# A change to a kernel

A Trainium2 kernel in Tile for eight cores. Each change is traced through the code before it is run; then its result is given, and at the end why.

## The inputs

From the reference program:

~~~python
kernel_name = 'mk_macaron_d1_jaxref_r8_b7d470'
_drawn_inputs = setup_float32
def setup_float32(seed: int=0):
    np.random.seed(seed)
    _w = jnp.asarray
    def _L0_attn_setup():
        import jax, jax.numpy as jnp
        import numpy as np
        B, T, C = (4, 512, 128)
        H = 16
        D = C // H
        W_SCALE = 0.02
        key = jax.random.key(0)
        ks = jax.random.split(key, 9)
        inp = {'x': jax.random.normal(ks[0], (B, T, C), dtype=jnp.float32)}
        for i, nm in enumerate(['q', 'k', 'v', 'o']):
            inp[f'W{nm}'] = jax.random.normal(ks[1 + i], (C, C), dtype=jnp.float32) * W_SCALE
            inp[f'b{nm}'] = jnp.zeros((C,), dtype=jnp.float32)
        return inp
    _L0_attn_in = _L0_attn_setup()
    def _L0_ffn_setup():
        import jax, jax.numpy as jnp
        import numpy as np
        E = 8
        K = 2
        CAP_FACTOR = 1.0
        key = jax.random.key(0)
        k0, k1, k2, k3 = jax.random.split(key, 4)
        B, S, M, H = (4, 256, 128, 512)
        x = jax.random.normal(k0, (B, S, M), jnp.float32)
        wg = jax.random.normal(k1, (M, E), jnp.float32) * 0.02
        w1 = jax.random.normal(k2, (E, M, H), jnp.float32) * 0.02
        b1 = jnp.zeros((E, H), jnp.float32)
        w2 = jax.random.normal(k3, (E, H, M), jnp.float32) * 0.02
        b2 = jnp.zeros((E, M), jnp.float32)
        return {'x': x, 'wg': wg, 'w1': w1, 'b1': b1, 'w2': w2, 'b2': b2}
    _L0_ffn_in = _L0_ffn_setup()
    _d = {'L0_attn_x': _L0_attn_in['x'], 'L0_attn_Wq': _L0_attn_in['Wq'], 'L0_attn_bq': _L0_attn_in['bq'], 'L0_attn_Wk': _L0_attn_in['Wk'], 'L0_attn_bk': _L0_attn_in['bk'], 'L0_attn_Wv': _L0_attn_in['Wv'], 'L0_attn_bv': _L0_attn_in['bv'], 'L0_attn_Wo': _L0_attn_in['Wo'], 'L0_attn_bo': _L0_attn_in['bo'], 'L0_ffn_wg': _L0_ffn_in['wg'], 'L0_ffn_w1': _L0_ffn_in['w1'], 'L0_ffn_b1': _L0_ffn_in['b1'], 'L0_ffn_w2': _L0_ffn_in['w2'], 'L0_ffn_b2': _L0_ffn_in['b2']}
    _x0 = _d['L0_attn_x']
    _d['L0_attn_x'] = jax.random.normal(jax.random.fold_in(jax.random.key(0), 1), (8, 512, 128), dtype=_x0.dtype)
    del _x0
    return _d
def setup_float32(seed=0):
    import zlib
    import numpy as np
    out = dict(_drawn_inputs(seed))
    spreads = {'L0_attn_bq': (0.0, 2.0),
     'L0_attn_bk': (0.0, 2.0),
     'L0_attn_bv': (0.0, 0.369),
     'L0_attn_bo': (0.0, 0.1),
     'L0_ffn_b1': (0.0, 0.381),
     'L0_ffn_b2': (0.0, 0.1)}
    factors = {'L0_attn_Wq': 37.826, 'L0_attn_Wk': 23.844, 'L0_attn_Wv': 8.0}
    for name, (base, spread) in spreads.items():
        noise = np.random.default_rng([zlib.crc32(name.encode()), seed]).standard_normal(out[name].shape)
        drawn = base * np.exp(spread * noise) if base else spread * noise
        out[name] = jnp.asarray(drawn.astype(out[name].dtype))
    for name, factor in factors.items():
        out[name] = (out[name] * factor).astype(out[name].dtype)
    return out
def setup_inputs():
    return {k: jnp.asarray(v).astype(jnp.bfloat16) for k, v in setup_float32(0).items()}
~~~

## The kernel

This version passes the check below.

~~~python
import ml_dtypes
import numpy as np
import concourse.bass as bass
from concourse import mybir
from concourse.kernels.custom_comms.mesh import tile_mesh_allgather_device
BF = mybir.dt.bfloat16
F32 = mybir.dt.float32
ALU = mybir.AluOpType
ACTF = mybir.ActivationFunctionType
AX = mybir.AxisListType
GROUPS = [list(range(8))]
CAP = 1024.0
def input_shard_spec():
    return {"L0_attn_x": (("core_a", "core_b", "hbm"), None, None)}
def bc(ap, axis, n):
    a = ap.unsqueeze(axis)
    shape = list(a.shape)
    shape[axis] = n
    return a.to_broadcast(shape)
def kernel(tc, ins, outs):
    nc = tc.nc
    x, out = ins["L0_attn_x"], outs[0]
    p = np.arange(128)
    ident = np.eye(128)
    lstr = (p[:, None] < p[None, :]).astype(np.float64)
    blk16 = ((p[:, None] // 8) == np.arange(16)[None, :]).astype(np.float64)
    bmask = ((p[:, None] // 8) == (p[None, :] // 8)).astype(np.float64)
    fold = np.eye(128)
    fold[127, :] = -1.0
    fold[:, 127] = 0.0
    ctab = nc.inline_tensor(
        np.concatenate([ident, fold, lstr, bmask, blk16], 1).astype(ml_dtypes.bfloat16), name="ctab"
    )
    lt = np.zeros((8, 8, 128), np.float32)
    for me in range(8):
        lt[me, :me, :] = 1.0
    ltab = nc.inline_tensor(lt.astype(ml_dtypes.bfloat16), name="ltab")
    with (
        tc.sbuf_pool(name="const", bufs=1) as cp,
        tc.sbuf_pool(name="work", bufs=1) as wp,
        tc.sbuf_pool(name="hp", bufs=5) as hp,
        tc.sbuf_pool(name="prp", bufs=4) as prp,
        tc.psum_pool(name="pu", bufs=4) as pu,
        tc.psum_pool(name="py", bufs=2) as py,
        tc.psum_pool(name="pm", bufs=2) as pm,
    ):
        x_bf = cp.tile([128, 4, 128], BF, name="x_bf")
        xr = x[:, :, :].rearrange("b (p j) c -> p (b j) c", p=128)
        ct = cp.tile([128, 528], BF, name="ct")
        wg = cp.tile([128, 8], BF, name="wg")
        w1r = cp.tile([128, 8, 512], BF, name="w1r")
        w1 = cp.tile([128, 8, 512], BF, name="w1")
        w2 = cp.tile([128, 8, 4, 128], BF, name="w2")
        wraw = cp.tile([128, 4, 128], BF, name="wraw")
        w1v = ins["L0_ffn_w1"][:, :, :].rearrange("e c h -> c e h")
        w2v = ins["L0_ffn_w2"][:, :, :].rearrange("e (p k) c -> p e k c", k=4)
        nc.sync.dma_start(out=x_bf[:, 0:2, :], in_=xr[:, 0:2, :])
        nc.scalar.dma_start(out=x_bf[:, 2:4, :], in_=xr[:, 2:4, :])
        nc.sync.dma_start(out=ct[:], in_=ctab[:, :])
        nc.scalar.dma_start(out=wg[:], in_=ins["L0_ffn_wg"][:, :])
        nc.scalar.preload_act_table_set("natural_log_exp_and_others")
        for e in (slice(0, 1), slice(1, 2), slice(2, 4), slice(4, 6), slice(6, 8)):
            nc.sync.dma_start(out=w1r[:, e, :], in_=w1v[:, e, :])
        idn, fld, lst, bm, b16 = ct[:, 0:128], ct[:, 128:256], ct[:, 256:384], ct[:, 384:512], ct[:, 512:528]
        pid = nc.gpsimd.partition_id()
        lme = cp.tile([8, 128], BF, name="lme")
        nc.gpsimd.dma_start(out=lme[:], in_=ltab[bass.ds(pid, 1), :, :].rearrange("o r p -> (o r) p"))
        b2s = cp.tile([8, 128], BF, name="b2s")
        nc.sync.dma_start(out=w1[127:128, :, :], in_=ins["L0_ffn_b1"][:, :].unsqueeze(0))
        nc.sync.dma_start(out=b2s[:], in_=ins["L0_ffn_b2"][:, :])
        nc.sync.dma_start(out=w2[:, 0:2, :, :], in_=w2v[:, 0:2, :, :])
        bkv = cp.tile([2, 256], BF, name="bkv")
        nc.gpsimd.memset(bkv[:, 0:128], 1.0)
        nc.gpsimd.memset(bkv[:, 128:256], 0.0)
        bq2 = cp.tile([2, 128], BF, name="bq2")
        nc.gpsimd.memset(bq2[:], 1.0)
        bo = cp.tile([1, 128], BF, name="bo")
        hold = cp.tile([1, 32], BF, name="hold")
        def late_loads(cnt):
            nc.sync.dma_start(out=hold[:], in_=cnt)
            nc.sync.dma_start(out=w2[:, 2:4, :, :], in_=w2v[:, 2:4, :, :])
            nc.sync.dma_start(out=w2[:, 4:8, :, :], in_=w2v[:, 4:8, :, :])
            for i, n in enumerate("qkvo"):
                nc.sync.dma_start(out=wraw[:, i, :], in_=ins["L0_attn_W" + n][:, :])
            nc.sync.dma_start(out=bkv[0:1, 0:128], in_=ins["L0_attn_bk"][:].unsqueeze(0))
            nc.sync.dma_start(out=bkv[0:1, 128:256], in_=ins["L0_attn_bv"][:].unsqueeze(0))
            nc.sync.dma_start(out=bq2[0:1, :], in_=ins["L0_attn_bq"][:].unsqueeze(0))
            nc.sync.dma_start(out=bo[:], in_=ins["L0_attn_bo"][:].unsqueeze(0))
        junk = cp.tile([128, 512], BF, name="junk")
        nc.vector.memset(junk[:], 1.0)
        one2 = cp.tile([2, 512], BF, name="one2")
        nc.vector.memset(one2[:], 1.0)
        onec = cp.tile([128, 1], BF, name="onec")
        nc.vector.memset(onec[:], 1.0)
        one8 = cp.tile([8, 128], BF, name="one8")
        nc.vector.memset(one8[:], 1.0)
        epsr = cp.tile([1, 8], BF, name="epsr")
        for e in range(8):
            nc.vector.memset(epsr[:, e : e + 1], -1e-7 * e)
        e127 = cp.tile([1, 128], BF, name="e127")
        nc.vector.memset(e127[:], 0.0)
        nc.vector.memset(e127[:, 127:128], 1.0)
        epst = cp.tile([128, 1], F32, name="epst")
        nc.vector.memset(epst[:], 1e-5)
        neg1 = cp.tile([128, 1], F32, name="neg1")
        nc.vector.memset(neg1[:], -1.0)
        H0, H1 = slice(0, 2), slice(2, 4)
        xnf = []
        for i in range(2):
            t = wp.tile([128, 4, 128], BF, name="xnf%d" % i)
            nc.gpsimd.memset(t[:, :, 127:128], 1.0)
            xnf.append(t)
        class Norm:
            def __init__(self, xin, xn, tg, ncol):
                self.xin, self.xn, self.tg, self.ncol = xin, xn, tg, ncol
                self.st = wp.tile([128, 4, 6], F32, name="st" + tg)
                self.mv = wp.tile([128, 4, 2], F32, name="mv" + tg)
                self.lg = wp.tile([128, 4], F32, name="lg" + tg)
                self.rs = wp.tile([128, 4], F32, name="rs" + tg)
                self.xt = wp.tile([128, 4, 128], BF, name="xt" + tg)
            def stats(self, js):
                for j in range(js.start, js.stop):
                    nc.vector.bn_stats(self.st[:, j, :], self.xin[:, j, :])
                for j in range(js.start, js.stop):
                    nc.vector.bn_aggr(self.mv[:, j, :], self.st[:, j, :])
                nc.scalar.activation(self.lg[:, js], self.mv[:, js, 1], ACTF.Ln, bias=epst[:])
                nc.scalar.activation(self.rs[:, js], self.lg[:, js], ACTF.Exp, scale=-0.5)
            def normalise(self, js, pool=False):
                for j in range(js.start, js.stop):
                    eng = nc.gpsimd if pool and j == js.stop - 1 else nc.vector
                    eng.tensor_scalar(
                        self.xn[:, j, 0 : self.ncol], self.xin[:, j, 0 : self.ncol],
                        self.mv[:, j, 0:1], self.rs[:, j : j + 1], ALU.subtract, ALU.mult,
                    )
            def transpose(self, js, on_act=False):
                n = js.stop - js.start
                tp = pm.tile([128, n, 128], BF, name="tp", tag="m")
                for j in range(js.start, js.stop):
                    nc.tensor.transpose(tp[:, j - js.start, :], self.xn[:, j, :], idn)
                if on_act:
                    nc.scalar.activation(self.xt[:, js, :], tp[:], ACTF.Copy)
                else:
                    nc.vector.tensor_copy(self.xt[:, js, :], tp[:])
            def apply(self, js, on_act=False):
                self.normalise(js)
                self.transpose(js, on_act)
        class Ffn:
            def __init__(self, xin, nrm, tg, res, dve_relu):
                self.xin, self.xt, self.tg, self.res = xin, nrm.xt, tg, res
                self.w1k = w1[:].rearrange("c e (p k) -> c e k p", k=4)
                self.hs = {}
                self.first = []
                self.dve_relu = dve_relu
                self.ys = {}
                self.mx = wp.tile([128, 4, 8], F32, name="mx" + tg)
                self.acc = wp.tile([128, 4, 128], F32, name="acc" + tg)
                self.lps = None
            def logits(self, js):
                if self.lps is None:
                    self.lps = pm.tile([128, 4, 8], F32, name="lps" + self.tg, tag="m")
                for j in range(js.start, js.stop):
                    nc.tensor.matmul(self.lps[:, j, :], lhsT=self.xt[:, j, :], rhs=wgf[:, 0:8], start=True, stop=False)
                    nc.tensor.matmul(self.lps[:, j, :], lhsT=self.xt[:, j, :], rhs=wgf[:, 8:16], start=False, stop=True)
                for j in range(js.start, js.stop):
                    nc.vector.max(self.mx[:, j, :], self.lps[:, j, :])
            def counts(self):
                tg, mx = self.tg, self.mx
                M = wp.tile([128, 4, 2, 8], BF, name="M" + tg)
                self.M = M
                nc.vector.tensor_tensor(M[:], bc(self.lps[:], 2, 2), bc(mx[:, :, 0:2], 3, 8), ALU.is_equal)
                Mf = M[:].rearrange("p j k e -> p j (k e)")
                self.Mf = Mf
                cps = pm.tile([1, 2, 16], F32, name="cps", tag="m")
                for i in range(2):
                    nc.tensor.matmul(cps[:], lhsT=onec[:], rhs=Mf[:, 2 * i : 2 * i + 2, :], start=(i == 0), stop=(i == 1))
                cnt = wp.tile([1, 32], BF, name="cnt" + tg)
                nc.vector.tensor_copy(cnt[:], cps[:].rearrange("p i f -> p (i f)"))
                every = wp.tile([8, 32], BF, name="every" + tg)
                self.every, self.cnt = every, cnt
                with tc.collective(replica_groups=GROUPS, shared_outs=[every[:]], sems=1) as cc:
                    (recv,) = cc.sems
                    inc = cc.remote_dma_broadcast_einops(
                        every[:], cnt[:], remote_sem=recv, repeat="R p f -> S (R p) f"
                    )
                    cc.wait_inc(recv, inc, acquire=[every[:]])
            def ratio(self):
                tg, mx = self.tg, self.mx
                self.d = wp.tile([128, 4], F32, name="d" + tg)
                self.ex = wp.tile([128, 4], F32, name="ex" + tg)
                nc.vector.tensor_tensor(self.d[:], mx[:, :, 1], mx[:, :, 0], ALU.subtract)
                nc.scalar.activation(self.ex[:], self.d[:], ACTF.Exp)
            def weights(self):
                tg, d, ex = self.tg, self.d, self.ex
                g = wp.tile([128, 4, 2], F32, name="g" + tg)
                nc.vector.tensor_scalar(d[:], ex[:], 1.0, 2.0, ALU.add, ALU.mult)
                nc.vector.reciprocal(g[:, :, 0], d[:])
                nc.vector.tensor_tensor(g[:, :, 1], g[:, :, 0], ex[:], ALU.mult)
                self.MG = wp.tile([128, 4, 2, 8], F32, name="MG" + tg)
                nc.vector.tensor_tensor(self.MG[:], self.M[:], bc(g[:], 3, 8), ALU.mult)
            def positions(self):
                Mf = self.Mf
                self.pos = pm.tile([128, 4, 16], F32, name="pos", tag="m")
                for j in range(4):
                    nc.tensor.matmul(self.pos[:], lhsT=lst, rhs=bc(Mf[:, j, :], 1, 4), start=(j == 0), stop=False)
                for j in range(3):
                    nc.tensor.matmul(self.pos[:, j + 1 : 4, :], lhsT=idn, rhs=bc(Mf[:, j, :], 1, 3 - j), start=False, stop=False)
            def gates(self):
                tg, every, pos = self.tg, self.every, self.pos
                for i in range(2):
                    nc.tensor.matmul(pos[:], lhsT=lme[:], rhs=bc(every[:, 16 * i : 16 * i + 16], 1, 4), start=False, stop=False)
                    nc.tensor.matmul(
                        pos[:, :, 8:16], lhsT=one8[:], rhs=bc(every[:, 16 * i : 16 * i + 8], 1, 4), start=False, stop=(i == 1)
                    )
                V = wp.tile([128, 4, 16], F32, name="V" + tg)
                nc.vector.scalar_tensor_tensor(
                    V[:], pos[:], CAP, self.MG[:].rearrange("p j k e -> p j (k e)"), ALU.is_lt, ALU.mult
                )
                self.G = wp.tile([128, 4, 8], F32, name="G" + tg)
                nc.vector.tensor_tensor(self.G[:], V[:, :, 0:8], V[:, :, 8:16], ALU.add)
                self.Gb = wp.tile([128, 4, 8], BF, name="Gb" + tg)
                nc.vector.tensor_tensor(self.Gb[:], V[:, :, 0:8], V[:, :, 8:16], ALU.add)
            def bias2a(self):
                gtp = pm.tile([8, 4, 128], F32, name="gtp", tag="m")
                for j in range(4):
                    nc.tensor.matmul(gtp[:, j, :], lhsT=self.Gb[:, j, :], rhs=idn, start=True, stop=True)
                self.gt = wp.tile([8, 4, 128], BF, name="gt" + self.tg)
                nc.scalar.activation(self.gt[:], gtp[:], ACTF.Copy)
            def bias2b(self):
                bps = pm.tile([128, 4, 128], F32, name="bps", tag="m")
                for j in range(4):
                    nc.tensor.matmul(bps[:, j, :], lhsT=self.gt[:, j, :], rhs=b2s[:], start=True, stop=True)
                nc.vector.tensor_tensor(self.acc[:], bps[:], self.xin[:], ALU.add)
            def up(self, u):
                hf, e = u // 8, u % 8
                h = hp.tile([128, 4, 256], BF, name="h", tag="h")
                self.hs[u] = h
                rhs = self.xt[:, 2 * hf : 2 * hf + 2, :].rearrange("c j t -> c (j t)")
                for a in range(2):
                    ps = pu.tile([128, 2, 256], F32, name="ups", tag="u")
                    for k in range(2):
                        nc.tensor.matmul(ps[:, k, :], lhsT=self.w1k[:, e, 2 * a + k, :], rhs=rhs, start=True, stop=True)
                    if a == 1 and u in self.dve_relu:
                        nc.vector.tensor_scalar(h[:, 2:4, :], ps[:], 0.0, None, ALU.max)
                    else:
                        nc.scalar.activation(h[:, 2 * a : 2 * a + 2, :], ps[:], ACTF.Relu)
            def down(self, u):
                hf, e = u // 8, u % 8
                y = py.tile([128, 2, 128], F32, name="y", tag="y")
                self.ys[u] = y
                for j in range(2):
                    for k in range(4):
                        nc.tensor.matmul(
                            y[:, j, :], lhsT=self.hs[u][:, k, 128 * j : 128 * j + 128], rhs=w2[:, e, k, :],
                            start=(k == 0), stop=(k == 3),
                        )
            def combine(self, u):
                hf, e = u // 8, u % 8
                js = slice(2 * hf, 2 * hf + 2)
                y = self.ys[u]
                if e >= (6 if hf == 0 else 5):
                    for i in range(2):
                        j = 2 * hf + i
                        nc.vector.scalar_tensor_tensor(
                            (self.res if e == 7 else self.acc)[:, j, :], y[:, i, :], self.G[:, j, e : e + 1],
                            self.acc[:, j, :], ALU.mult, ALU.add,
                        )
                else:
                    pr = prp.tile([128, 2, 128], F32, name="pr", tag="pr")
                    nc.vector.tensor_tensor(pr[:], y[:], bc(self.G[:, js, e], 2, 128), ALU.mult)
                    if u <= 1:
                        self.first.append(pr)
                    else:
                        self.gather(js, pr)
            def gather(self, js, pr):
                nc.gpsimd.tensor_tensor(self.acc[:, js, :], self.acc[:, js, :], pr[:], ALU.add)
            def run(self, hook):
                for u in range(16):
                    if u != 0:
                        self.up(u)
                    hook(u, 0)
                    if u == 0:
                        self.weights()
                        self.positions()
                    if u == 1:
                        self.gates()
                    if u >= 2:
                        self.down(u - 2)
                        if u == 4:
                            self.bias2b()
                            for pr in self.first:
                                self.gather(H0, pr)
                        self.combine(u - 2)
                    if u == 2:
                        self.bias2a()
                    hook(u, 1)
                for u in (14, 15):
                    if u == 15:
                        hook(u, 2)
                    self.down(u)
                    self.combine(u)
        ENG = {mybir.EngineType.SP, mybir.EngineType.PE, mybir.EngineType.Activation, mybir.EngineType.DVE}
        with tc.manual_schedule(engines=ENG):
            def keep_warm(n):
                warm = py.tile([128, 512], F32, name="warm", tag="y")
                for i in range(n):
                    nc.tensor.matmul(warm[:], lhsT=junk[:, 0:128], rhs=junk[:], start=True, stop=True)
            def tick_over(n):
                warm = py.tile([128, 512], F32, name="warm", tag="y")
                for i in range(n):
                    nc.tensor.matmul(warm[:, 0:128], lhsT=junk[:, 0:128], rhs=junk[:, 0:128], start=True, stop=True)
            keep_warm(6)
            n1 = Norm(x_bf, xnf[0], "1", 127)
            n1.stats(H0)
            n1.stats(H1)
            wgp = pm.tile([128, 8], F32, name="wgp", tag="m")
            nc.tensor.matmul(wgp[:], lhsT=e127[:], rhs=epsr[:], start=True, stop=False)
            nc.tensor.matmul(wgp[:], lhsT=fld, rhs=wg[:], start=False, stop=True)
            tick_over(4)
            wgf = cp.tile([128, 16], BF, name="wgf")
            x1 = wp.tile([128, 4, 128], F32, name="x1")
            f1 = Ffn(x_bf, n1, "1", x1, (8, 10, 12, 14, 15))
            def fold_w1(e, on_act):
                wps = pm.tile([128, 512], F32, name="wps", tag="m")
                nc.tensor.matmul(wps[:], lhsT=fld, rhs=w1r[:, e, :], start=True, stop=True)
                if on_act:
                    nc.scalar.activation(w1[0:127, e, :], wps[0:127, :], ACTF.Copy)
                else:
                    nc.vector.tensor_copy(w1[0:127, e, :], wps[0:127, :])
            n1.normalise(H0)
            n1.normalise(H1)
            nc.vector.tensor_copy(wgf[:, 0:8], wgp[:])
            nc.vector.tensor_tensor(wgf[:, 8:16], wgp[:], wgf[:, 0:8], ALU.subtract)
            n1.transpose(H0, True)
            tick_over(3)
            fold_w1(0, True)
            n1.transpose(H1)
            tick_over(4)
            f1.logits(H0)
            fold_w1(1, True)
            f1.logits(H1)
            f1.ratio()
            f1.up(0)
            f1.counts()
            late_loads(f1.cnt[:])
            tick_over(6)
            def fold_rest(u):
                if u <= 5:
                    fold_w1(u + 2, False)
            xn2 = wp.tile([128, 4, 128], BF, name="xn2")
            n2 = Norm(x1, xn2, "2", 128)
            xt2 = n2.xt
            fq = wp.tile([128, 512], BF, name="fq")
            eq = wp.tile([128, 512], F32, name="eq")
            rq = wp.tile([128, 512], F32, name="rq")
            fk = wp.tile([128, 4, 128], BF, name="fk")
            ek = wp.tile([128, 4, 128], F32, name="ek")
            rk = wp.tile([128, 4, 128], F32, name="rk")
            vv = wp.tile([128, 4, 144], BF, name="vv")
            nc.gpsimd.memset(vv[:, :, 128:144], 1.0)
            wt = cp.tile([128, 4, 128], BF, name="wt")
            def prep_attn():
                wps = pm.tile([128, 4, 128], BF, name="wtp", tag="m")
                for i in range(4):
                    nc.tensor.transpose(wps[:, i, :], wraw[:, i, :], idn)
                nc.scalar.activation(wt[:], wps[:], ACTF.Copy)
            kq = {}
            def project(js, pools):
                kp, vp, qp = (p.tile([128, 2, 128], F32, name="kvq", tag=t) for p, t in pools)
                for j in range(js.start, js.stop):
                    i = j - js.start
                    nc.tensor.matmul(kp[:, i, :], lhsT=one2[:, 0:128], rhs=bkv[:, 0:128], start=(i == 0), stop=False)
                    nc.tensor.matmul(vp[:, i, :], lhsT=one2[:, 0:128], rhs=bkv[:, 128:256], start=(i == 0), stop=False)
                nc.tensor.matmul(qp[:], lhsT=bq2[:], rhs=one2[:, 0:256], start=True, stop=False)
                kq[js.start] = kp, vp, qp[:].rearrange("c j t -> c (j t)")
            def project2(js):
                kp, vp, qp = kq[js.start]
                for w, y in ((1, kp), (2, vp)):
                    for j in range(js.start, js.stop):
                        i = j - js.start
                        nc.tensor.matmul(y[:, i, :], lhsT=xt2[:, j, :], rhs=wt[:, w, :], start=False, stop=(i == 1))
                nc.tensor.matmul(qp, lhsT=wt[:, 0, :], rhs=xt2[:, js, :].rearrange("c j t -> c (j t)"), start=False, stop=True)
            def phi_k1(js):
                kp, vp, qp = kq[js.start]
                nc.vector.tensor_scalar(rk[:, js, :], kp[:], 1.0, None, ALU.min)
                nc.scalar.activation(ek[:, js, :], rk[:, js, :], ACTF.Exp, bias=neg1[:])
            def phi_k2(js):
                nc.vector.tensor_tensor(fk[:, js, :], ek[:, js, :], kq[js.start][0][:], ALU.max)
            def copy_v(js):
                nc.scalar.activation(vv[:, js, 0:128], kq[js.start][1][:], ACTF.Copy)
            def phi_q1(js):
                qp = kq[js.start][2]
                ts = slice(128 * js.start, 128 * js.stop)
                nc.scalar.activation(rq[:, ts], qp, ACTF.Relu, bias=1.0, scale=-1.0)
                nc.scalar.activation(eq[:, ts], rq[:, ts], ACTF.Exp, scale=-1.0)
            def phi_q2(js):
                ts = slice(128 * js.start, 128 * js.stop)
                nc.vector.tensor_tensor(fq[:, ts], eq[:, ts], kq[js.start][2], ALU.max)
            spun = {}
            def spin(n):
                if "t" not in spun:
                    spun["t"] = pm.tile([128, 512], F32, name="spun", tag="m")
                for i in range(n):
                    nc.tensor.matmul(spun["t"][:, 0:128], lhsT=junk[:, 0:128], rhs=junk[:, 0:128], start=True, stop=True)
            def hook1(u, ph):
                if ph == 0:
                    fold_rest(u)
                    return
                if u == 6:
                    prep_attn()
                if u == 9:
                    n2.stats(H0)
                if u == 10:
                    n2.normalise(H0)
                if u == 11:
                    n2.transpose(H0)
                if ph == 2:
                    project(H0, ((pu, "u"), (pu, "u"), (pu, "u")))
                    project2(H0)
                    phi_k1(H0)
                    copy_v(H0)
                    phi_q1(H0)
            f1.run(hook1)
            n2.stats(H1)
            phi_k2(H0)
            project(H1, ((py, "y"), (py, "y"), (pu, "u")))
            spin(10)
            n2.normalise(H1, True)
            phi_q2(H0)
            spin(10)
            n2.transpose(H1, True)
            spin(5)
            project2(H1)
            phi_k1(H1)
            copy_v(H1)
            phi_k2(H1)
            phi_q1(H1)
            spin(12)
            kv = pu.tile([128, 144], F32, name="kv", tag="u")
            for j in range(4):
                nc.tensor.matmul(kv[:], lhsT=fk[:, j, :], rhs=vv[:, j, :], start=(j == 0), stop=(j == 3))
            kvm = wp.tile([128, 144], BF, name="kvm")
            nc.vector.tensor_tensor(kvm[:], kv[:], ct[:, 384:528], ALU.mult)
            phi_q2(H1)
            spin(4)
            o = wp.tile([128, 4, 128], BF, name="o")
            den = wp.tile([128, 4, 16], F32, name="den")
            rden = wp.tile([128, 4, 16], F32, name="rden")
            ot = wp.tile([128, 4, 128], BF, name="ot")
            x2 = wp.tile([128, 4, 128], F32, name="x2")
            n3 = Norm(x2, xnf[1], "3", 127)
            x3 = wp.tile([128, 4, 128], BF, name="x3")
            f2 = Ffn(x2, n3, "3", x3, (3, 5, 7, 9, 11, 13, 15))
            nps, aps, otp = {}, {}, {}
            def numden(js):
                nps[js.start] = pu.tile([128, 2, 144], F32, name="nps", tag="u")
                for i in range(2):
                    j = js.start + i
                    nc.tensor.matmul(
                        nps[js.start][:, i, :], lhsT=fq[:, 128 * j : 128 * j + 128], rhs=kvm[:],
                        start=True, stop=True,
                    )
            def divide(js):
                np_ = nps[js.start]
                nc.vector.tensor_scalar(den[:, js, :], np_[:, :, 128:144], 1e-6, None, ALU.max)
                nc.vector.reciprocal(rden[:, js, :], den[:, js, :])
                nc.vector.tensor_tensor(
                    o[:, js, :].rearrange("p j (h e) -> p j h e", h=16),
                    np_[:, :, 0:128].rearrange("p j (h e) -> p j h e", h=16),
                    bc(rden[:, js, :], 3, 8),
                    ALU.mult,
                )
            def out_bias(js):
                aps[js.start] = py.tile([128, 2, 128], F32, name="aps", tag="y")
                for i in range(2):
                    nc.tensor.matmul(
                        aps[js.start][:, i, :], lhsT=one2[0:1, 0:128], rhs=bo[:], start=(i == 0), stop=False
                    )
            def turn(js):
                otp = pm.tile([128, 2, 128], BF, name="otp", tag="m")
                for i in range(2):
                    nc.tensor.transpose(otp[:, i, :], o[:, js.start + i, :], idn)
                nc.scalar.activation(ot[:, js, :], otp[:], ACTF.Copy)
            def out_proj(js):
                for i in range(2):
                    nc.tensor.matmul(
                        aps[js.start][:, i, :], lhsT=ot[:, js.start + i, :], rhs=wt[:, 3, :], start=False, stop=(i == 1)
                    )
                nc.vector.tensor_tensor(x2[:, js, :], aps[js.start][:], x1[:, js, :], ALU.add)
            numden(H0)
            numden(H1)
            out_bias(H0)
            out_bias(H1)
            divide(H0)
            spin(8)
            turn(H0)
            divide(H1)
            spin(5)
            out_proj(H0)
            turn(H1)
            n3.stats(H0)
            spin(5)
            out_proj(H1)
            n3.normalise(H0, True)
            spin(12)
            n3.transpose(H0, True)
            n3.stats(H1)
            spin(6)
            f2.logits(H0)
            f2.up(0)
            n3.normalise(H1, True)
            n3.transpose(H1)
            f2.logits(H1)
            f2.ratio()
            f2.counts()
            spun.clear()
            ov = out[:, :, :].rearrange("r (p j) c -> p r j c", p=128)
            def send(js):
                got = cp.tile([128, 8, 256], BF, name="got%d" % js.start)
                tile_mesh_allgather_device(
                    tc, got[:], x3[:, js, :].rearrange("p j c -> p (j c)"), "R p f -> S p R f", replica_groups=GROUPS
                )
                nc.sync.dma_start(out=ov[:, :, js, :], in_=got[:].rearrange("p r (j c) -> p r j c", j=2))
            def hook2(u, ph):
                if ph == 1 and u == 10:
                    send(H0)
            f2.run(hook2)
            send(H1)
~~~

## The check

Each version is built for the chip and then run in the instruction-level simulator with its race detector on. The run must end, and the outputs must be finite and agree with the reference within bounds. A version can fail by a data race, a semaphore race, a deadlock, NaN or inf, wrong values, a read of memory that it has not written, or a refusal by the build. The simulator fills memory that was never written with NaN and refuses most reads of bytes that still belong to an earlier tile. Tile gives a tile its slot at its first write; tiles of one tag take their slots in the order in which the code first writes them, while other ready work may be reordered; a deadlock over slots is found when the kernel is built.

## Change 1, to the kernel above

~~~diff
--- before.py
+++ after.py
@@ -38,7 +38,7 @@
     with (
         tc.sbuf_pool(name="const", bufs=1) as cp,
         tc.sbuf_pool(name="work", bufs=1) as wp,
-        tc.sbuf_pool(name="hp", bufs=5) as hp,
+        tc.sbuf_pool(name="hp", bufs=6) as hp,
         tc.sbuf_pool(name="prp", bufs=4) as prp,
         tc.psum_pool(name="pu", bufs=4) as pu,
         tc.psum_pool(name="py", bufs=2) as py,
@@ -105,6 +105,8 @@
         neg1 = cp.tile([128, 1], F32, name="neg1")
         nc.vector.memset(neg1[:], -1.0)
         H0, H1 = slice(0, 2), slice(2, 4)
+        G3, Q2, Q3 = slice(0, 3), slice(2, 3), slice(3, 4)
+        UNITS = [(js, e) for js in (H0, Q2, Q3) for e in range(8)]
         xnf = []
         for i in range(2):
             t = wp.tile([128, 4, 128], BF, name="xnf%d" % i)
@@ -118,18 +120,18 @@
                 self.lg = wp.tile([128, 4], F32, name="lg" + tg)
                 self.rs = wp.tile([128, 4], F32, name="rs" + tg)
                 self.xt = wp.tile([128, 4, 128], BF, name="xt" + tg)
-            def stats(self, js):
+            def stats(self, js, src=None):
                 for j in range(js.start, js.stop):
-                    nc.vector.bn_stats(self.st[:, j, :], self.xin[:, j, :])
+                    nc.vector.bn_stats(self.st[:, j, :], self.xin[:, j, :] if src is None else src[:, j - js.start, :])
                 for j in range(js.start, js.stop):
                     nc.vector.bn_aggr(self.mv[:, j, :], self.st[:, j, :])
                 nc.scalar.activation(self.lg[:, js], self.mv[:, js, 1], ACTF.Ln, bias=epst[:])
                 nc.scalar.activation(self.rs[:, js], self.lg[:, js], ACTF.Exp, scale=-0.5)
-            def normalise(self, js, pool=False):
+            def normalise(self, js, src=None):
                 for j in range(js.start, js.stop):
-                    eng = nc.gpsimd if pool and j == js.stop - 1 else nc.vector
-                    eng.tensor_scalar(
-                        self.xn[:, j, 0 : self.ncol], self.xin[:, j, 0 : self.ncol],
+                    x_j = self.xin[:, j, 0 : self.ncol] if src is None else src[:, j - js.start, 0 : self.ncol]
+                    nc.vector.tensor_scalar(
+                        self.xn[:, j, 0 : self.ncol], x_j,
                         self.mv[:, j, 0:1], self.rs[:, j : j + 1], ALU.subtract, ALU.mult,
                     )
             def transpose(self, js, on_act=False):
@@ -231,41 +233,44 @@
                     nc.tensor.matmul(bps[:, j, :], lhsT=self.gt[:, j, :], rhs=b2s[:], start=True, stop=True)
                 nc.vector.tensor_tensor(self.acc[:], bps[:], self.xin[:], ALU.add)
             def up(self, u):
-                hf, e = u // 8, u % 8
-                h = hp.tile([128, 4, 256], BF, name="h", tag="h")
+                js, e = UNITS[u]
+                n = js.stop - js.start
+                h = hp.tile([128, 4, 128 * n], BF, name="h", tag="h")
                 self.hs[u] = h
-                rhs = self.xt[:, 2 * hf : 2 * hf + 2, :].rearrange("c j t -> c (j t)")
-                for a in range(2):
-                    ps = pu.tile([128, 2, 256], F32, name="ups", tag="u")
-                    for k in range(2):
-                        nc.tensor.matmul(ps[:, k, :], lhsT=self.w1k[:, e, 2 * a + k, :], rhs=rhs, start=True, stop=True)
-                    if a == 1 and u in self.dve_relu:
-                        nc.vector.tensor_scalar(h[:, 2:4, :], ps[:], 0.0, None, ALU.max)
+                rhs = self.xt[:, js, :].rearrange("c j t -> c (j t)")
+                kk = 4 // n
+                for a in range(n):
+                    ps = pu.tile([128, kk, 128 * n], F32, name="ups", tag="u")
+                    for k in range(kk):
+                        nc.tensor.matmul(ps[:, k, :], lhsT=self.w1k[:, e, kk * a + k, :], rhs=rhs, start=True, stop=True)
+                    if a == n - 1 and u in self.dve_relu:
+                        nc.vector.tensor_scalar(h[:, kk * a : kk * a + kk, :], ps[:], 0.0, None, ALU.max)
                     else:
-                        nc.scalar.activation(h[:, 2 * a : 2 * a + 2, :], ps[:], ACTF.Relu)
+                        nc.scalar.activation(h[:, kk * a : kk * a + kk, :], ps[:], ACTF.Relu)
             def down(self, u):
-                hf, e = u // 8, u % 8
-                y = py.tile([128, 2, 128], F32, name="y", tag="y")
+                js, e = UNITS[u]
+                n = js.stop - js.start
+                y = py.tile([128, n, 128], F32, name="y", tag="y")
                 self.ys[u] = y
-                for j in range(2):
+                for j in range(n):
                     for k in range(4):
                         nc.tensor.matmul(
                             y[:, j, :], lhsT=self.hs[u][:, k, 128 * j : 128 * j + 128], rhs=w2[:, e, k, :],
                             start=(k == 0), stop=(k == 3),
                         )
             def combine(self, u):
-                hf, e = u // 8, u % 8
-                js = slice(2 * hf, 2 * hf + 2)
+                js, e = UNITS[u]
+                n = js.stop - js.start
                 y = self.ys[u]
-                if e >= (6 if hf == 0 else 5):
-                    for i in range(2):
-                        j = 2 * hf + i
+                if e >= 6:
+                    for i in range(n):
+                        j = js.start + i
                         nc.vector.scalar_tensor_tensor(
                             (self.res if e == 7 else self.acc)[:, j, :], y[:, i, :], self.G[:, j, e : e + 1],
                             self.acc[:, j, :], ALU.mult, ALU.add,
                         )
                 else:
-                    pr = prp.tile([128, 2, 128], F32, name="pr", tag="pr")
+                    pr = prp.tile([128, n, 128], F32, name="pr", tag="pr")
                     nc.vector.tensor_tensor(pr[:], y[:], bc(self.G[:, js, e], 2, 128), ALU.mult)
                     if u <= 1:
                         self.first.append(pr)
@@ -273,31 +278,32 @@
                         self.gather(js, pr)
             def gather(self, js, pr):
                 nc.gpsimd.tensor_tensor(self.acc[:, js, :], self.acc[:, js, :], pr[:], ALU.add)
-            def run(self, hook):
-                for u in range(16):
-                    if u != 0:
-                        self.up(u)
-                    hook(u, 0)
-                    if u == 0:
-                        self.weights()
-                        self.positions()
-                    if u == 1:
-                        self.gates()
-                    if u >= 2:
-                        self.down(u - 2)
-                        if u == 4:
+            def run(self, n0, hook):
+                self.weights()
+                self.positions()
+                done = 0
+                def lower(upto):
+                    nonlocal done
+                    while done < 24 and done <= upto:
+                        self.down(done)
+                        if done == 2:
                             self.bias2b()
                             for pr in self.first:
                                 self.gather(H0, pr)
-                        self.combine(u - 2)
-                    if u == 2:
-                        self.bias2a()
-                    hook(u, 1)
-                for u in (14, 15):
-                    if u == 15:
-                        hook(u, 2)
-                    self.down(u)
-                    self.combine(u)
+                        self.combine(done)
+                        hook("down", done)
+                        if done == 0:
+                            self.bias2a()
+                        done += 1
+                for u in range(n0, 24):
+                    self.up(u)
+                    hook("up", u)
+                    if u == n0:
+                        self.gates()
+                    else:
+                        lower(min(u - 2 if u < 10 else u - 3, done + 1))
+                hook("last", 23)
+                lower(23)
         ENG = {mybir.EngineType.SP, mybir.EngineType.PE, mybir.EngineType.Activation, mybir.EngineType.DVE}
         with tc.manual_schedule(engines=ENG):
             def keep_warm(n):
@@ -318,7 +324,7 @@
             tick_over(4)
             wgf = cp.tile([128, 16], BF, name="wgf")
             x1 = wp.tile([128, 4, 128], F32, name="x1")
-            f1 = Ffn(x_bf, n1, "1", x1, (8, 10, 12, 14, 15))
+            f1 = Ffn(x_bf, n1, "1", x1, (10, 13, 16, 19, 22))
             def fold_w1(e, on_act):
                 wps = pm.tile([128, 512], F32, name="wps", tag="m")
                 nc.tensor.matmul(wps[:], lhsT=fld, rhs=w1r[:, e, :], start=True, stop=True)
@@ -342,7 +348,8 @@
             f1.up(0)
             f1.counts()
             late_loads(f1.cnt[:])
-            tick_over(6)
+            fold_w1(2, False)
+            tick_over(4)
             def fold_rest(u):
                 if u <= 5:
                     fold_w1(u + 2, False)
@@ -365,19 +372,20 @@
                 nc.scalar.activation(wt[:], wps[:], ACTF.Copy)
             kq = {}
             def project(js, pools):
-                kp, vp, qp = (p.tile([128, 2, 128], F32, name="kvq", tag=t) for p, t in pools)
-                for j in range(js.start, js.stop):
-                    i = j - js.start
+                n = js.stop - js.start
+                kp, vp, qp = (p.tile([128, n, 128], F32, name="kvq", tag=t) for p, t in pools)
+                for i in range(n):
                     nc.tensor.matmul(kp[:, i, :], lhsT=one2[:, 0:128], rhs=bkv[:, 0:128], start=(i == 0), stop=False)
                     nc.tensor.matmul(vp[:, i, :], lhsT=one2[:, 0:128], rhs=bkv[:, 128:256], start=(i == 0), stop=False)
-                nc.tensor.matmul(qp[:], lhsT=bq2[:], rhs=one2[:, 0:256], start=True, stop=False)
+                nc.tensor.matmul(qp[:], lhsT=bq2[:], rhs=one2[:, 0 : 128 * n], start=True, stop=False)
                 kq[js.start] = kp, vp, qp[:].rearrange("c j t -> c (j t)")
             def project2(js):
                 kp, vp, qp = kq[js.start]
                 for w, y in ((1, kp), (2, vp)):
                     for j in range(js.start, js.stop):
-                        i = j - js.start
-                        nc.tensor.matmul(y[:, i, :], lhsT=xt2[:, j, :], rhs=wt[:, w, :], start=False, stop=(i == 1))
+                        nc.tensor.matmul(
+                            y[:, j - js.start, :], lhsT=xt2[:, j, :], rhs=wt[:, w, :], start=False, stop=(j == js.stop - 1)
+                        )
                 nc.tensor.matmul(qp, lhsT=wt[:, 0, :], rhs=xt2[:, js, :].rearrange("c j t -> c (j t)"), start=False, stop=True)
             def phi_k1(js):
                 kp, vp, qp = kq[js.start]
@@ -391,6 +399,8 @@
                 qp = kq[js.start][2]
                 ts = slice(128 * js.start, 128 * js.stop)
                 nc.scalar.activation(rq[:, ts], qp, ACTF.Relu, bias=1.0, scale=-1.0)
+            def phi_qe(js):
+                ts = slice(128 * js.start, 128 * js.stop)
                 nc.scalar.activation(eq[:, ts], rq[:, ts], ACTF.Exp, scale=-1.0)
             def phi_q2(js):
                 ts = slice(128 * js.start, 128 * js.stop)
@@ -401,46 +411,62 @@
                     spun["t"] = pm.tile([128, 512], F32, name="spun", tag="m")
                 for i in range(n):
                     nc.tensor.matmul(spun["t"][:, 0:128], lhsT=junk[:, 0:128], rhs=junk[:, 0:128], start=True, stop=True)
-            def hook1(u, ph):
-                if ph == 0:
-                    fold_rest(u)
-                    return
-                if u == 6:
-                    prep_attn()
-                if u == 9:
-                    n2.stats(H0)
-                if u == 10:
-                    n2.normalise(H0)
-                if u == 11:
-                    n2.transpose(H0)
-                if ph == 2:
-                    project(H0, ((pu, "u"), (pu, "u"), (pu, "u")))
-                    project2(H0)
-                    phi_k1(H0)
-                    copy_v(H0)
-                    phi_q1(H0)
-            f1.run(hook1)
-            n2.stats(H1)
-            phi_k2(H0)
-            project(H1, ((py, "y"), (py, "y"), (pu, "u")))
-            spin(10)
-            n2.normalise(H1, True)
-            phi_q2(H0)
-            spin(10)
-            n2.transpose(H1, True)
-            spin(5)
-            project2(H1)
-            phi_k1(H1)
-            copy_v(H1)
-            phi_k2(H1)
-            phi_q1(H1)
+            x1h = wp.tile([128, 4, 128], BF, name="x1h")
+            x1l = wp.tile([128, 4, 128], BF, name="x1l")
+            def split(js):
+                nc.gpsimd.tensor_copy(x1h[:, js, :], x1[:, js, :])
+                nc.gpsimd.tensor_tensor(x1l[:, js, :], x1[:, js, :], x1h[:, js, :], ALU.subtract)
+            def hook1(what, u):
+                if what == "up":
+                    if u <= 5:
+                        fold_w1(u + 2, False)
+                    if u == 8:
+                        prep_attn()
+                    if u == 11:
+                        n2.normalise(H0)
+                    if u == 13:
+                        n2.transpose(H0)
+                    if u == 20:
+                        n2.normalise(Q2)
+                    if u == 22:
+                        n2.transpose(Q2)
+                elif what == "down":
+                    if u == 7:
+                        n2.stats(H0)
+                    if u == 15:
+                        n2.stats(Q2)
+                    if u == 22:
+                        phi_k1(G3)
+                        copy_v(G3)
+                        phi_q1(G3)
+                        split(G3)
+                else:
+                    project(G3, ((pu, "u"), (pu, "u"), (pu, "u")))
+                    project2(G3)
+            f1.run(1, hook1)
+            n2.stats(Q3)
+            phi_k2(G3)
+            phi_qe(G3)
+            project(Q3, ((py, "y"), (py, "y"), (pu, "u")))
             spin(12)
+            n2.normalise(Q3)
+            phi_q2(G3)
+            n2.transpose(Q3, True)
+            split(Q3)
+            spin(3)
+            project2(Q3)
+            phi_k1(Q3)
+            copy_v(Q3)
+            phi_k2(Q3)
+            phi_q1(Q3)
+            phi_qe(Q3)
+            spin(6)
             kv = pu.tile([128, 144], F32, name="kv", tag="u")
             for j in range(4):
                 nc.tensor.matmul(kv[:], lhsT=fk[:, j, :], rhs=vv[:, j, :], start=(j == 0), stop=(j == 3))
             kvm = wp.tile([128, 144], BF, name="kvm")
             nc.vector.tensor_tensor(kvm[:], kv[:], ct[:, 384:528], ALU.mult)
-            phi_q2(H1)
+            phi_q2(Q3)
             spin(4)
             o = wp.tile([128, 4, 128], BF, name="o")
             den = wp.tile([128, 4, 16], F32, name="den")
@@ -449,7 +475,7 @@
             x2 = wp.tile([128, 4, 128], F32, name="x2")
             n3 = Norm(x2, xnf[1], "3", 127)
             x3 = wp.tile([128, 4, 128], BF, name="x3")
-            f2 = Ffn(x2, n3, "3", x3, (3, 5, 7, 9, 11, 13, 15))
+            f2 = Ffn(x2, n3, "3", x3, (4, 6, 9, 12, 15, 18, 21))
             nps, aps, otp = {}, {}, {}
             def numden(js):
                 nps[js.start] = pu.tile([128, 2, 144], F32, name="nps", tag="u")
@@ -471,10 +497,11 @@
                 )
             def out_bias(js):
                 aps[js.start] = py.tile([128, 2, 128], F32, name="aps", tag="y")
+                y = aps[js.start][:]
+                nc.tensor.matmul(y, lhsT=idn, rhs=x1h[:, js, :], start=True, stop=False)
+                nc.tensor.matmul(y, lhsT=idn, rhs=x1l[:, js, :], start=False, stop=False)
                 for i in range(2):
-                    nc.tensor.matmul(
-                        aps[js.start][:, i, :], lhsT=one2[0:1, 0:128], rhs=bo[:], start=(i == 0), stop=False
-                    )
+                    nc.tensor.matmul(y[:, i, :], lhsT=one2[0:1, 0:128], rhs=bo[:], start=False, stop=False)
             def turn(js):
                 otp = pm.tile([128, 2, 128], BF, name="otp", tag="m")
                 for i in range(2):
@@ -485,43 +512,51 @@
                     nc.tensor.matmul(
                         aps[js.start][:, i, :], lhsT=ot[:, js.start + i, :], rhs=wt[:, 3, :], start=False, stop=(i == 1)
                     )
-                nc.vector.tensor_tensor(x2[:, js, :], aps[js.start][:], x1[:, js, :], ALU.add)
+            def norm3(js):
+                n3.normalise(js, aps[js.start])
+                nc.scalar.activation(x2[:, js, :], aps[js.start][:], ACTF.Copy)
             numden(H0)
             numden(H1)
             out_bias(H0)
             out_bias(H1)
             divide(H0)
-            spin(8)
+            spin(4)
             turn(H0)
             divide(H1)
-            spin(5)
+            spin(4)
             out_proj(H0)
+            n3.stats(H0, aps[0])
+            spin(2)
             turn(H1)
-            n3.stats(H0)
             spin(5)
             out_proj(H1)
-            n3.normalise(H0, True)
-            spin(12)
+            norm3(H0)
+            n3.stats(H1, aps[2])
+            spin(5)
             n3.transpose(H0, True)
-            n3.stats(H1)
-            spin(6)
+            norm3(H1)
+            spin(4)
             f2.logits(H0)
             f2.up(0)
-            n3.normalise(H1, True)
+            f2.up(1)
             n3.transpose(H1)
             f2.logits(H1)
             f2.ratio()
+            f2.up(2)
             f2.counts()
             spun.clear()
             ov = out[:, :, :].rearrange("r (p j) c -> p r j c", p=128)
             def send(js):
-                got = cp.tile([128, 8, 256], BF, name="got%d" % js.start)
+                n = js.stop - js.start
+                got = cp.tile([128, 8, 128 * n], BF, name="got%d" % js.start)
                 tile_mesh_allgather_device(
                     tc, got[:], x3[:, js, :].rearrange("p j c -> p (j c)"), "R p f -> S p R f", replica_groups=GROUPS
                 )
-                nc.sync.dma_start(out=ov[:, :, js, :], in_=got[:].rearrange("p r (j c) -> p r j c", j=2))
-            def hook2(u, ph):
-                if ph == 1 and u == 10:
+                nc.sync.dma_start(out=ov[:, :, js, :], in_=got[:].rearrange("p r (j c) -> p r j c", j=n))
+            def hook2(what, u):
+                if what == "down" and u == 7:
                     send(H0)
-            f2.run(hook2)
-            send(H1)
+                if what == "down" and u == 15:
+                    send(Q2)
+            f2.run(3, hook2)
+            send(Q3)
~~~

### Trace

**1. Hunks in order.**
- `hp` goes from 5 to 6 slots. `G3`, `Q2`, `Q3` and `UNITS` (24 entries) are new.
- `Norm.stats` and `normalise` gain `src`; the Pool option goes.
- `up`, `down` and `combine` take `js, e = UNITS[u]`, with tiles shaped by `n` (tags h, u, y, pr).
- `run(n0, hook)` has a `lower` cursor. The relu lists change, and `fold_w1(2, False)` moves ahead of `run`.
- `project`/`project2` take widths 3 and 1. `phi_q1` loses its Exp to `phi_qe`.
- `split` writes `x1h` and `x1l`, which `out_bias` reads. `norm3` reads `aps` on DVE and ACT.
- f2 issues three `up` calls before `run`. `send` runs three times.

**2. Shapes in `up`.** For H0, n=2 and kk=2, so two `ups` tiles of 2·256·4 = 2048 B are used. For Q2, n=1 and kk=4, so one tile of 4·128·4 = 2048 B: one bank either way. At u=8, a=0, `h[:, 0:4, :]` is written whole, and `kk * a + k` covers 0..3. `down` reads `h[:, k, 0:128]` for j=0. Every element of h has a writer. A relu on DVE at u=10 (a=0=n-1) covers the tile. Shapes agree.

**3. The cursor in f1, n0=1.**
- u=1: `up(1)`, `fold_w1(3)`, `gates`.
- u=2: `lower(min(0,1))` gives down 0, then `bias2a`.
- u=4: down 2, preceded in combine order by `bias2b` and the two stored gathers.
- u=9: down 7. u=10: `lower(7)` with done=8 does nothing. u=11: down 8. u=18: down 15. u=23: down 20. Then "last", and downs 21, 22, 23.

Is each folded weight ready? w1[0], w1[1] and w1[2] are folded before `run`; `up(3)` follows the fold at u=1, and `up(7)` follows the fold at u=5. Each fold precedes its reader.

**4. The cursor in f2, n0=3.** u=3 does `up(3)` and `gates`. At u=4, `min(2, 1)`=1 gives downs 0 and 1. At u=5, `min(3, 3)` gives downs 2 and 3. At u=6 down 4 follows. Live h tiles peak after `up(4)`: units 0..4, five of six slots. At u=5 units 2..5 live. In the tail four live. No wait for an h slot depends on a later instruction.

**5. acc and pr.** Could a gather run before `acc` exists? Units 0 and 1 only append to `first`; `bias2b` writes `acc[:]` at done==2, ahead of the gathers and of `combine(2)`. At most three pr tiles wait on it, against four slots. For Q2, `bc(self.G[:, js, e], 2, 128)` is [128,1,128], matching `y` and `acc[:, js, :]`. Units with e>=6 read `acc` after the Pool adds, and Tile tracks that dependency.

**6. Norm 2.** H0: `stats` after down 7 (u=9), `normalise` at u=11, `transpose` at u=13. x1[:, 0:2] is written by `combine(7)`. Q2: stats after down 15 (u=18), normalise at u=20, transpose at u=22. The "last" hook then reads `xt2` columns 0..2, all written. `wt` comes from `prep_attn` at u=8. Producers all precede readers.

**7. PSUM slots at the tail of f1.** `project(G3, ...)` needs three u slots. The latest `ups` tiles are 20 to 23, one each; their relus come earlier on ACT and DVE, 22 on DVE. Those relus do not wait on the projection. A kvq tile is 3·128·4 = 1536 B, one bank. `project(Q3)` takes two y slots after y22 and y23, whose combines precede on DVE, and the fourth u slot. `kv` then needs a u slot: kp of G3 is released by `phi_k2(G3)` and vp by `copy_v(G3)`, both already issued. No cycle here.

**8. Accumulation in kvq.** `start=(i == 0)` clears the bank's bits; i=1 and 2 overwrite because their bits are clear, and `project2` adds. The Trainium skill's PSUM page states exactly this: a first flag clears the whole bank's bits, and a matmul without it overwrites where the bit is clear. For n=1 the first matmul is also the only bias matmul. qp takes N=384 from `one2[:, 0:384]`, inside its 512. The sums are right.

**9. phi ordering.** `phi_k1(G3)` and `phi_q1(G3)` run after down 22; `phi_k2(G3)` and `phi_qe(G3)` follow the run; `phi_q2(G3)` follows `phi_qe`. Q3 has `phi_qe(Q3)` before `phi_q2(Q3)`. fq columns 0..383 and 384..511 are both written before `numden`. fk and vv have all four j before `kv`. The split of Exp leaves no unwritten `eq`.

**10. split and out_bias.** `split(G3)` reads x1[:, 0:3], done at down 15; `split(Q3)` follows down 23. Operands are SBUF on Pool, which is legal. `out_bias(H1)` reads j=2 and 3, one from each split, both earlier in the code. The first matmul starts the full 256 columns; x1l, bias and `out_proj` add. The aps tiles take the y slots of Q3's kp and vp, released by `phi_k2(Q3)` and `copy_v(Q3)`. bf16 high plus low keeps about 16 bits of x1, far finer than the bf16 `xn` that feeds routing. Values should hold.

**11. aps read by DVE and ACT.** `n3.normalise(js, aps[js.start])` reads PSUM on DVE, then `nc.scalar.activation(x2[:, js, :], aps[js.start][:], ACTF.Copy)` reads the same bank. By the Trainium skill's PSUM page, read against read of one bank also collides. Does anything order them? No data dependency does; Tile itself serialises any same-bank pair of two engines within a tensor. `aps` is one tile, so the ACT read is held behind the DVE read. The next DVE op, `n3.stats(H1, aps[2])`, uses another bank. Each DVE instruction has one PSUM tensor input. x2 is complete before `bias2b` reads it as `self.xin`.

**12. The m slots.** `spun` holds one slot from `spin(12)` to the last `spin(4)`. Meanwhile tp(Q3), otp(H0), otp(H1) and tp(H0) follow one another in the other slot, each freed by an ACT copy issued before the next. After the last spin, `lps` takes one and tp(H1) the other; `cps` follows tp(H1), and `pos` follows. In f1, `cps`, wps2, `pos` and wps3 alternate likewise, and wps2's DVE copy precedes everything that needs its slot. No slot deadlock.

**13. f2 early units.** `up(0)`, `up(1)` and `up(2)` read xt of H0 only, written by `n3.transpose(H0, True)`. Six `ups` tiles pass through four slots, with relus on ACT that wait on nothing later. `logits(H1)` follows the H1 transpose.

**14. Sends.** Names `got0`, `got2`, `got3` are distinct; their bytes total 4+2+2 KiB as before. x3[:, 2] is written at down 15 and x3[:, 3] at down 23, each before its send. Output rows are disjoint. The body of `tile_mesh_allgather_device` is not printed, so its semaphores cannot be traced for a third call. SBUF grows by 4 KiB, which is small.

**15. Weighing.** No fault was found on the printed lines. The riskiest new access is the pair of reads of `aps` by DVE and ACT, closed by Tile's same-bank serialisation of the `aps` tile in `norm3`. The third unseen collective is the remaining doubt, followed by a small numeric shift in routing. The forecast is a pass.

Verdict before the run: it passes the check (chance of passing: 80 in 100).

### Result

The version passed the check.

## Why change 1 passed

A near version read memory that it had not written, or went out of bounds:

~~~text
concourse.bass_interp.WorkerFailure: Worker process crashed during simulation: 1 (exit code 1), 2 (exit code 1), 3 (exit code 1), 4 (exit code 1), 5 (exit code 1), 7 (exit code 1), 8 (exit code 1)
Worker 1 raised RuntimeError: Attempt to read data for sbuf tensor w1_119 (id: 10) accessed memory that's partially uninitialized
(The other workers' errors are in this exception's `raised`, and on stderr.)
~~~

From that version to this one:

~~~diff
--- before.py
+++ after.py
@@ -302,5 +302,5 @@
                         self.gates()
                     else:
-                        lower(min(u - 2, done) if u < 10 else u - 3)
+                        lower(min(u - 2 if u < 10 else u - 3, done + 1))
                 hook("last", 23)
                 lower(23)
@@ -349,5 +349,6 @@
             f1.counts()
             late_loads(f1.cnt[:])
-            tick_over(6)
+            fold_w1(2, False)
+            tick_over(4)
             def fold_rest(u):
                 if u <= 5:
~~~

The place most easily broken is the first read of `w1[:, 2, :]`. Before the change, `run` started at u=0, and `hook(u, 0)` called `fold_rest(0)`, which issued `fold_w1(2, False)` ahead of `up(2)`. Now `f1.run(1, hook1)` starts at u=1, and its hook `fold_w1(u + 2, False)` covers only experts 3 to 7 over u=1..5. Experts 0 and 1 are folded earlier, so expert 2 would have no producer.

The added `fold_w1(2, False)` after `late_loads(f1.cnt[:])` is that producer. Code order then gives Tile the dependency from the copy into `w1[0:127, 2, :]` to the matmuls of `up(2)`.

The near version has `tick_over(6)` there and no such fold. Its message says that a read of `w1_119` met memory that is "partially uninitialized". That fits: the bias DMA fills `w1[127:128, :, :]` for every expert, while rows 0 to 126 of expert 2 were never written.

The deciding rule is the checker's: a matmul may not read memory that was never written. It is shown by the message; the missing writer is shown by the code.

The trace in hindsight. Step 3 decided it: "w1[0], w1[1] and w1[2] are folded before `run`", with the fold of expert 3 at u=1 and of expert 7 at u=5. Recounted, the eight experts each get one fold before their reader. The trace did not single this out as the riskiest place; it named the two reads of `aps`, which step 11 closes by Tile's same-bank serialisation.

Step 14 rested on the unprinted body of `tile_mesh_allgather_device`, and "Values should hold" in step 10 was an estimate. The pass settles both for the simulator. It settles nothing about the chip.

To carry over. When a loop that produces data through a per-trip hook starts at a later trip, list every index the skipped trips produced and find the line that now writes each before its first reader.
